# A change to a kernel

A Trainium2 kernel in raw Bass. Each change is traced through the code before it is run; then its result is given, and at the end why.

## The inputs

The reference program's inputs, by name, type and shape:

~~~text
x: float32 [8, 56, 128]
ctx_1024: float32 [8, 1500, 128]
g_xattn: float32 [1]
g_ffn: float32 [1]
L0_xattn_w_q: float32 [128, 1024]
L0_xattn_w_k: float32 [128, 1024]
L0_xattn_w_v: float32 [128, 1024]
L0_xattn_w_o: float32 [1024, 128]
L0_ffn_router_w: float32 [128, 14]
L0_ffn_rms_w: float32 [14, 128]
L0_ffn_w1: float32 [14, 128, 256]
L0_ffn_w2: float32 [14, 256, 128]
L0_ffn_rms_w_s: float32 [2, 128]
L0_ffn_w1_s: float32 [2, 128, 256]
L0_ffn_w2_s: float32 [2, 256, 128]
~~~

## The kernel

This version passes the check below. Parts that the changes do not touch are left out, as marked.

~~~python
from contextlib import ExitStack
import concourse.bass as bass
from concourse import mybir
FP32 = mybir.dt.float32
FP32R = mybir.dt.float32r
BF16 = mybir.dt.bfloat16
INT32 = mybir.dt.int32
ACT = mybir.ActivationFunctionType
ALU = mybir.AluOpType
AX = mybir.AxisListType
B, Q, D = 8, 56, 128
KEYS = 1500
HEADS, HEAD = 16, 64
INNER = HEADS * HEAD
ROUTED, SHARED, HIDDEN = 14, 2, 256
EXPERTS = ROUTED + SHARED
TOKENS = B * Q
P = 128
PAIRS = B // 2
ROWS = 2 * Q
SLOT = 64
BANK = 512
KC = 12
KP = KEYS // KC
CHUNKS = INNER // P
GROUPS = HEADS // 4
SCALE = HEAD ** -0.5
MASKED = -10000.0
LN_EPS = 1e-5
RMS_EPS = 1.1920929e-07
GATE_EPS = 1e-9
MASK_FACTOR = 25.0
SCORE_LIMIT = 4900.0
CTX_COLS = KEYS * D // P
GUARD_LIMIT = SCORE_LIMIT ** 2 / (2 * SCALE ** 2 * D * P)
def head_of(group, i):
    return 8 * (group // 2) + 2 * i + group % 2
RING_JOBS = (
# ... lines 39 to 45 left out
RING_BANKS = 4
WARM_PRODUCTS = 38
SPLIT_PRODUCTS = 4
LAST_PRODUCTS = 6
FIRST_PRODUCTS = 6
FOLD_PRODUCTS = 10
WHOLE = [0, 1, 2, EXPERTS - 1]
PARTED = [e for e in range(EXPERTS) if e not in WHOLE]
FULL_SLOTS = 8
PART_SLOTS = 4
SPREAD = 3
GATE_GROUPS = [(3, 4), (4, 5), (5, 7), (7, ROUTED)]
GATE_ROWS = 32
CTX_SLOTS = 4
AHEAD = 6
G_HEAD_STEPS = 4
G_BATCH_STEPS = 1 + HEADS * G_HEAD_STEPS
DVE_MIX = f"C{PAIRS - 1}.0.1"
SPLIT_JOBS = [j for j in RING_JOBS if j[0] in "AP"]
ACT_JOBS = [j for j in RING_JOBS if j in SPLIT_JOBS or (j[0] == "C" and j != DVE_MIX)
            or j in ("K15", "M0", "M1") or (j[0] == "K" and int(j[1:]) % 2 == 0)]
DVE_JOBS = [j for j in RING_JOBS if j in SPLIT_JOBS or j not in ACT_JOBS]
STACK = SLOT + Q
def build(nc, A, out):
    ctx = ExitStack()
    with ctx:
        def sb(name, shape, dt=FP32):
            return ctx.enter_context(nc.sbuf_tensor(name, shape, dt))
        def pb(name, shape, dt=FP32):
            return ctx.enter_context(nc.psum_tensor(name, shape, dt))
        def sem(name):
            return ctx.enter_context(nc.semaphore(name))
        wkq_space = sb("wkq_space", [P, 2 * INNER])
        wkq = wkq_space[:, :].rearrange("p (n w c d) -> p n w c d", n=2, w=2, c=CHUNKS // 2)
# ... lines 80 to 82 left out
        A_hi = sb("A_hi", [P, HEADS, D], FP32R)
        A_lo = sb("A_lo", [P, HEADS, D], FP32R)
        M = wkq_space[:, :].rearrange("p (h d) -> p h d", h=HEADS)
# ... lines 86 to 91 left out
        ctx_headT = sb("ctx_headT", [P, B * Q])
# ... lines 93 to 140 left out
        def first_weights(e):
            if e < SHARED or e in (6, 7):
                stage, place = stage_pair, e % 2
            elif e < 6:
                stage, place = first_stages[0], e - SHARED
            else:
                stage, place = first_stages[e // 4 - 1], e % 4
            return stage[:, place * HIDDEN:(place + 1) * HIDDEN]
        def second_weights(e):
            stage, place = second_stages[PARTED.index(e) // 4], PARTED.index(e) % 4
            return stage[:, place * HIDDEN:(place + 1) * HIDDEN]
# ... lines 152 to 180 left out
        gates = sb("gates", [ROWS, PAIRS, 2 * GATE_ROWS])
        def lay(space, at, rows, n):
            return space[0:rows, at:at + n]
        x1T = xnT[:, :, :].rearrange("p b q -> p (b q)")[:, 0:TOKENS]
        gatesT = ctx_head_space[0:ROUTED, 0:TOKENS]
        gates_parts = ctx_headT_hi[0:2 * GATE_ROWS, :]
        spread = ctx_headT_lo[0:2 * GATE_ROWS, 0:SPREAD * P].rearrange("p (n m) -> p n m", n=SPREAD)
        result = ctx_headT
        key_space = keyproj[:, :, :].rearrange("p h n -> p (h n)")
        prob_space = probs[:, :, :, :].rearrange("p s h k -> p (s h k)")
# ... lines 191 to 201 left out
        def parts(space, n):
            return [space[:, s * 2 * TOKENS:(s + 1) * 2 * TOKENS].rearrange("p (c n) -> p c n", c=2)
                    for s in range(n)]
        hidden_slots = key_space.rearrange("p (s c n) -> p s c n", s=FULL_SLOTS, c=2)
        hi_slots = (parts(A_hi[:, :, :].rearrange("p h d -> p (h d)"), 2)
                    + parts(ctx_hi_space, 1) + parts(probs_hi_space, 1))
        lo_slots = (parts(A_lo[:, :, :].rearrange("p h d -> p (h d)"), 2)
                    + parts(ctx_lo_space, 1) + parts(probs_lo_space, 1))
        def hidden(e):
            return hidden_slots[:, e % FULL_SLOTS, :, :]
        def hidden_part(slots, e):
            return slots[PARTED.index(e) % PART_SLOTS]
        g_max = sb("g_max", [Q, 1])
        g_sum = sb("g_sum", [Q, 1])
        g_inv = sb("g_inv", [Q, 1])
        gates_dram = nc.dram_tensor("gates_dram", [ROUTED, TOKENS], FP32, kind="Internal").ap()
        g_attn_dram = nc.dram_tensor("g_attn_dram", [TOKENS, D], FP32, kind="Internal").ap()
        ring = pb("ring", [P, RING_BANKS, BANK])
        score_ps = pb("score_ps", [P, 2, BANK])
        attn_ps = pb("attn_ps", [P, BANK])
        misc_ps = pb("misc_ps", [P, BANK])
        guard_rows = score_ps[0:1, 1, 0:2 * P]
        first_tiles = (PAIRS - 1) * ROWS
        h_parts = [(range(PAIRS - 1), slice(0, first_tiles), misc_ps),
                   ([PAIRS - 1], slice(first_tiles, TOKENS), attn_ps)]
        def logit_col(t):
            return first_tiles + t * ROUTED
        last_sums = [ring[:, n, 0:TOKENS // 2] for n in range(2)]
        out_sums = score_ps[:, 0, 0:TOKENS]
        gatesT_ps = score_ps[0:2 * GATE_ROWS, 1, 0:TOKENS]
        gate_banks = [misc_ps[:, 0:TOKENS], attn_ps[:, 0:TOKENS], score_ps[:, 1, 0:TOKENS]]
        x1T_ps = score_ps[:, 1, 0:TOKENS]
        halves = [slice(0, TOKENS // 2), slice(TOKENS // 2, TOKENS)]
        names = """wvo_loaded x_loaded ctx_head_loaded ctx_headT_loaded columns_loaded
            w1_shared_loaded w1_pair_loaded w2_shared_loaded w2_whole_loaded g_ctx_loaded
            ctx_headT_hi_ready ctx_headT_lo_ready
            ident_zero ident_ready causal_zero causal_slots causal_ready slots_zero moe_consts_ready
            ring_filled act_drained dve_drained vector_steps
            ln1_var_ready ln1_rstd_ready xn_ready tanh_ready
            scores_ready shifted_ready exp_ready probs_ready attn_done x1_ready
            squares_done guard_max_ready guard_rows_ready guard_ready
            probs_zero ctx_hi_ready ctx_lo_ready
            warm_ready table_loaded h_base_ready h_scale_ready g_h_scale_ready g_h_ready g_moment_steps
            g_hT_filled g_hT_hi_ready g_hT_ready ratio_square_ready
            ratio_ready h_ready hT_filled hT_ready hT_full_ready hT_hi_ready
            logits_filled logits_ready router_exp_ready
            w1_full_ready w1_hi_ready w1_scaled_ready w2_shared_scaled w2_hi_ready w2_split_ready
            hidden_filled hidden_ready hidden_gated hidden_hi_ready hidden_lo_ready
            x1T_filled x1T_ready gates_ready gatesT_filled gates_hi_ready gates_lo_ready gatesT_ready
            spread_ready gate_spread gates_stored
            expert_done half_done result_ready stored
            g_batch_ready g_ctxT_filled g_ctxT_ready g_A_ready
            g_key_filled g_key_ready g_score_filled g_max_ready g_exp_ready g_prob_ready
            g_probT_filled g_probT_ready g_mix_filled g_mix_ready g_out_filled g_vector_steps
            g_stored g_loaded g_x1_ready""".split()
        S = {n: sem(n) for n in names}
        wkq_loaded = [sem(f"wkq_loaded{n}") for n in range(2)]
        ctx_loaded = [sem(f"ctx_loaded{n}") for n in range(B // 2)]
        w1_loaded = [sem(f"w1_loaded{n}") for n in range(3)]
        w2_loaded = [sem(f"w2_loaded{n}") for n in range(3)]
        gates_loaded = [sem(f"gates_loaded{n}") for n in range(len(GATE_GROUPS))]
        def bank_of(job):
            return RING_JOBS.index(job) % RING_BANKS
        def evacuated(job):
            if job in DVE_JOBS:
                return S["dve_drained"], DVE_JOBS.index(job) + 1
            return S["act_drained"], ACT_JOBS.index(job) + 1
        def wait_bank_free(pe, job):
            n = RING_JOBS.index(job)
            if n >= RING_BANKS:
                pe.wait_ge(*evacuated(RING_JOBS[n - RING_BANKS]))
        def wait_filled(eng, job):
            eng.wait_ge(S["ring_filled"], RING_JOBS.index(job) + 1)
        def bank(job, cols=BANK, rows=P):
            return ring[0:rows, bank_of(job), 0:cols]
        def evacuation(job):
            kind = job.rstrip("0123456789.")
            if kind == "xnT":
                return [xnT[:, :, 0:Q]], bank(job, TOKENS).rearrange("p (b q) -> p b q", b=B)
            if kind in "AM":
                g = int(job[1:])
                return ([dst[:, 4 * g:4 * g + 4, :] for dst in {"A": (A_hi, A_lo), "M": (M,)}[kind]],
                        bank(job).rearrange("p (c d) -> p c d", c=4))
            if kind == "K":
                return [keyproj[:, int(job[1:]), :]], bank(job, B * Q)
            if kind == "P":
                g = int(job.split(".")[1])
                src = bank(job, rows=STACK).rearrange("p (c b s) -> p c b s", c=4, b=2)[:, :, :, 0:Q]
                return [dst[:, 4 * g:4 * g + 4, :].rearrange("p c (b q) -> p c b q", b=2)
                        for dst in (probs_hi, probs_lo)], src
            bb, odd = int(job.split(".")[1]), int(job.split(".")[2])
            return ([mixT[:, :, :].rearrange("p (c o) n -> p c o n", o=2)[:, :, odd, bb * Q:bb * Q + Q]],
                    bank(job, 8 * Q).rearrange("p (c q) -> p c q", c=8))
        block = ctx.enter_context(nc.Block())
        @block.sync
        def _(sp):
            def context(n):
                batches = slice(2 * n, 2 * n + 2)
                slots = slice(2 * n % CTX_SLOTS, 2 * n % CTX_SLOTS + 2)
                if 2 * n >= CTX_SLOTS:
                    sp.wait_ge(S["squares_done"], GROUPS + 2 * n + 2 - CTX_SLOTS)
                sp.dma_start(ctx_all[:, slots, :],
                             A["ctx_1024"][batches, :, :].rearrange("b k d -> b (k d)")
                             .rearrange("b (p c) -> p b c", p=P)).then_inc(ctx_loaded[n], 16)
            sp.dma_start(wkq[:, 0, :, :, :], A["wkq"][:, 0, :, :, :]).then_inc(wkq_loaded[0], 16)
            sp.dma_start(ctx_headT[:, :], A["ctx_headT"]).then_inc(S["ctx_headT_loaded"], 16)
            sp.dma_start(x_rows[:, :, :], A["x_rows"]).then_inc(S["x_loaded"], 16)
            sp.dma_start(wkq[:, 1, :, :, :], A["wkq"][:, 1, :, :, :]).then_inc(wkq_loaded[1], 16)
            sp.dma_start(columns[:, :], A["columns"]).then_inc(S["columns_loaded"], 16)
            sp.dma_start(ctx_head[:, :, :], A["ctx_head"]).then_inc(S["ctx_head_loaded"], 16)
            sp.dma_start(stage_pair[:, :], A["w1_shared"].rearrange("p e f -> p (e f)"))\
                .then_inc(S["w1_shared_loaded"], 16)
            sp.dma_start(wvo[:, :, :, :], A["wvo"]).then_inc(S["wvo_loaded"], 16)
            def first_four(n):
                e = (2, 8, 12)[n] - SHARED
                sp.dma_start(first_stages[n][:, :],
                             A["w1"][:, e:e + 4, :].rearrange("p e f -> p (e f)"))\
                    .then_inc(w1_loaded[n], 16)
            def second_four(n):
                e = PARTED[4 * n] - SHARED
                sp.dma_start(second_stages[n][:, :],
                             A["w2"][:, e:e + 4, :, :].rearrange("p e c d -> p (e c d)"))\
                    .then_inc(w2_loaded[n], 16)
            first_four(0)
            context(0)
            sp.wait_ge(S["ctx_lo_ready"], 1)
            first_four(1)
            sp.wait_ge(S["w1_scaled_ready"], SHARED)
            sp.dma_start(stage_pair[:, :], A["w1"][:, 6 - SHARED:8 - SHARED, :].rearrange("p e f -> p (e f)"))\
                .then_inc(S["w1_pair_loaded"], 16)
            context(1)
            sp.dma_start(w2_whole[:, 0:SHARED, :, :], A["w2_shared"]).then_inc(S["w2_shared_loaded"], 16)
            for n in (2, 3):
                sp.dma_start(w2_whole[:, n, :, :], A["w2"][:, WHOLE[n] - SHARED, :, :])\
                    .then_inc(S["w2_whole_loaded"], 16)
            wait_filled(sp, "M3")
            first_four(2)
            second_four(0)
            context(2)
            sp.wait_ge(S["w1_scaled_ready"], 12)
            second_four(1)
            context(3)
            sp.wait_ge(S["w1_scaled_ready"], EXPERTS)
            second_four(2)
            sp.wait_ge(S["gatesT_ready"], 1)
            sp.dma_start(gates_dram, gatesT).then_inc(S["gates_stored"], 16)
            sp.wait_ge(S["gates_stored"], 16)
            for n, (a, z) in enumerate(GATE_GROUPS):
                sp.dma_start(gate_tiles[:, a - SPREAD:z - SPREAD, :], gates_dram[a:z, :].partition_broadcast(P))\
                    .then_inc(gates_loaded[n], 16)
            for n, cols in enumerate(halves):
                sp.wait_ge(S["result_ready"], n + 1)
                sp.dma_start(out[:, cols], result[:, cols]).then_inc(S["stored"], 16)
            sp.wait_ge(S["stored"], 16 * len(halves))
        @block.gpsimd
        def _(pool):
# ... lines 358 to 369 left out
            for s in range(2):
                rows = mask[s * SLOT:(s + 1) * SLOT, :]
                nc.gpsimd.affine_select(out=rows, in_=rows, compare_op=ALU.is_ge, fill=MASKED / SCALE / MASK_FACTOR,
                                        base=0, pattern=[[-1, Q]], channel_multiplier=1)\
                    .then_inc(S["causal_slots"], 1)
# ... lines 375 to 390 left out
            def split_w1(experts):
                for e in experts:
# ... lines 393 to 398 left out
                    else:
                        pool.wait_ge(w1_loaded[0 if e < 6 else e // 4 - 1], 16)
                    nc.gpsimd.tensor_tensor(w1_full[:, :], first_weights(e),
                                            rms_cols[:, e:e + 1].to_broadcast([P, HIDDEN]), ALU.mult)\
# ... lines 403 to 410 left out
            def split_w2(experts):
                for e in experts:
                    n = PARTED.index(e)
                    weights = second_weights(e).rearrange("p (c d) -> p c d", c=2)
                    pool.wait_ge(w2_loaded[n // 4], 16)
                    nc.gpsimd.tensor_copy(w2_hi[:, n, :, :], weights)\
                        .then_inc(S["w2_hi_ready"], 1)
                    pool.wait_ge(S["w2_hi_ready"], n + 1)
                    nc.gpsimd.tensor_tensor(w2_lo[:, n, :, :], weights,
                                            w2_hi[:, n, :, :].bitcast(FP32), ALU.subtract)\
                        .then_inc(S["w2_split_ready"], 1)
            def second_scale(t):
                pool.wait_ge(S["h_base_ready"], t + 1)
                nc.gpsimd.tensor_tensor(h_scale[:, t:t + 1], h_base[:, t:t + 1],
                                        minus_half[:, 0:1], ALU.pow)\
                    .then_inc(S["h_scale_ready"], 1)
# ... lines 427 to 431 left out
            nc.gpsimd.tensor_tensor(ctx_lo[:, :, :], ctx_head[:, :, :],
                                    ctx_hi[:, :, :].bitcast(FP32), ALU.subtract)\
                .then_inc(S["ctx_lo_ready"], 1)
            pool.wait_ge(S["columns_loaded"], 16)
# ... lines 436 to 466 left out
        def _(pe):
            pe.wait_ge(S["warm_ready"], 1)
            def keep_warm(products, dst):
                for _n in range(products):
                    nc.tensor.matmul(dst, warm[:, :], warm[:, :], start=True, stop=True)
            keep_warm(WARM_PRODUCTS, misc_ps[:, 0:P])
            pe.wait_ge(S["ident_ready"], 1)
            def fold(n, kind, left, right):
                groups = (2 * n, 2 * n + 1)
                for g in groups:
                    wait_bank_free(pe, f"{kind}{g}")
                for i in range(4):
                    for g in groups:
                        rows = slice(HEAD * (g % 2), HEAD * (g % 2) + HEAD)
                        c = head_of(g, i) // 2
                        last = nc.tensor.matmul(ring[:, bank_of(f"{kind}{g}"), i * D:(i + 1) * D],
                                                left(rows, c), right(rows, c), start=True, stop=True)
                        if i == 3:
                            last.then_inc(S["ring_filled"], 1)
            def fold_last_keys():
                pe.wait_ge(wkq_loaded[1], 16)
                fold(1, "A", lambda rows, c: wkq[rows, 1, 0, c - 4, :],
                     lambda rows, c: wkq[rows, 1, 1, c - 4, :])
            def fold_values(n):
                if n == 0:
                    pe.wait_ge(S["wvo_loaded"], 16)
                fold(n, "M", lambda rows, c: wvT[rows, c, :], lambda rows, c: wo[rows, c, :])
            pe.wait_ge(wkq_loaded[0], 16)
            for g in range(2):
                for i in range(4):
                    rows = slice(HEAD * g, HEAD * g + HEAD)
                    c = head_of(g, i) // 2
                    last = nc.tensor.matmul(ring[:, bank_of(f"A{g}"), i * D:(i + 1) * D],
                                            wkq[rows, 0, 0, c, :], wkq[rows, 0, 1, c, :],
                                            start=True, stop=True)
                last.then_inc(S["ring_filled"], 1)
            keep_warm(FOLD_PRODUCTS, misc_ps[:, 0:P])
            def project_keys(s):
                job = f"K{s}"
                if s % 4 == 0:
                    pe.wait_ge(*evacuated(f"A{s // 4}"))
                if s == 0:
                    pe.wait_ge(S["ctx_headT_hi_ready"], 1)
                    pe.wait_ge(S["ctx_headT_lo_ready"], 1)
                wait_bank_free(pe, job)
                sums = ring[:, bank_of(job), 0:B * Q]
                nc.tensor.matmul(sums, A_hi[:, s, :], ctx_headT_hi[:, :], start=True, stop=False)
                nc.tensor.matmul(sums, A_hi[:, s, :], ctx_headT_lo[:, :], start=False, stop=False)
                nc.tensor.matmul(sums, A_lo[:, s, :], ctx_headT_hi[:, :], start=False, stop=True)\
                    .then_inc(S["ring_filled"], 1)
            for s in range(4):
                project_keys(s)
            fold_last_keys()
            for s in range(4, 8):
                project_keys(s)
            pe.wait_ge(S["xn_ready"], 1)
            wait_bank_free(pe, "xnT")
            for t in range(PAIRS):
                last = nc.tensor.transpose(ring[:, bank_of("xnT"), t * ROWS:(t + 1) * ROWS],
                                           xn_rows[:, t, :], ident[0:ROWS, 0:ROWS])
            last.then_inc(S["ring_filled"], 1)
# ... lines 528 to 551 left out
            def transpose_probs(t):
                for half in range(2):
# ... lines 554 to 556 left out
                    for i in range(4):
                        h = 8 * half + 2 * i
                        last = nc.tensor.transpose(
                            ring[:, bank_of(job), i * P:(i + 1) * P],
                            probs[:, t % 2, h:h + 2, :].rearrange("p h s -> p (h s)"), ident[:, :])
                    last.then_inc(S["ring_filled"], 1)
                    if t == 0:
                        keep_warm(FIRST_PRODUCTS, misc_ps[:, 0:P])
            def mix_context(t, bb):
                cols = slice(bb * Q, (bb + 1) * Q)
                for n, (weights, moving) in enumerate(((ctx_hi, probs_hi), (ctx_lo, probs_hi),
                                                       (ctx_hi, probs_lo))):
                    for half in range(2):
                        if bb == 0 and n == 0:
                            pe.wait_ge(S["act_drained"], ACT_JOBS.index(f"P{t}.{half}") + 1)
                        if bb == 0 and n == 2:
                            pe.wait_ge(S["dve_drained"], DVE_JOBS.index(f"P{t}.{half}") + 1)
                    for odd in range(2):
                        job = f"C{t}.{bb}.{odd}"
                        if n == 0:
                            wait_bank_free(pe, job)
                        rows = slice(odd * SLOT, odd * SLOT + Q)
                        last = nc.tensor.matmul(ring[:, bank_of(job), 0:8 * Q],
                                                weights[rows, 2 * t + bb, :], moving[rows, :, cols],
                                                start=(n == 0), stop=(n == 2))
                        if n == 2:
                            last.then_inc(S["ring_filled"], 1)
            def transpose_guard():
                pe.wait_ge(S["guard_max_ready"], 1)
                for k in range(2):
                    last = nc.tensor.transpose(guard_rows[:, k * P:(k + 1) * P],
                                               guard_max[:, k:k + 1], ident[:, :])
                last.then_inc(S["guard_rows_ready"], 1)
# ... lines 590 to 604 left out
            def transpose_rows(part, filled):
                tiles, cols, sums = h_parts[part]
                for t in tiles:
                    last = nc.tensor.transpose(sums[:, t * ROWS:(t + 1) * ROWS], h_rows[:, t, :],
                                               ident[0:ROWS, 0:ROWS])
                last.then_inc(filled, 1)
# ... lines 611 to 681 left out
            def router_logits(part):
                pe.wait_ge(S["hT_full_ready"], part + 1)
                for t in h_parts[part][0]:
                    last = nc.tensor.matmul(misc_ps[0:ROWS, logit_col(t):logit_col(t + 1)],
                                            hT[:, t * ROWS:(t + 1) * ROWS], router_w[:, :],
                                            start=True, stop=True)
                return last
            def hidden_products(e, cols=slice(0, TOKENS)):
                pe.wait_ge(S["w1_scaled_ready"], e + 1)
                for c in range(2):
                    hi, lo = (w[:, e, c * P:(c + 1) * P] for w in (w1_hi, w1_lo))
                    sums = ring[:, 2 * (e % 2) + c, cols]
                    nc.tensor.matmul(sums, hi, hT_hi[:, cols], start=True, stop=False)
                    nc.tensor.matmul(sums, hi, hT_lo[:, cols], start=False, stop=False)
                    last = nc.tensor.matmul(sums, lo, hT_hi[:, cols], start=False, stop=True)
                return last
            def next_hidden(e):
                pe.wait_ge(S["hidden_ready"], e - 1)
                hidden_products(e).then_inc(S["hidden_filled"], 1)
            def output_whole(e, sums, cols=slice(0, TOKENS)):
                if e < SHARED:
                    pe.wait_ge(S["w2_shared_scaled"], 1)
                    pe.wait_ge(S["hidden_ready"], e + 1)
                else:
                    pe.wait_ge(S["w2_whole_loaded"], 32)
                    pe.wait_ge(S["hidden_gated"], e - SHARED + 1)
                for c in range(2):
                    last = nc.tensor.matmul(sums, w2_whole[:, WHOLE.index(e), c, :],
                                            hidden(e)[:, c, cols], start=(e in (0, EXPERTS - 1) and c == 0),
                                            stop=(e == EXPERTS - 1 and c == 1))
                return last
            def output_parted(e, sums):
                n = PARTED.index(e)
                hi, lo = (hidden_part(slots, e) for slots in (hi_slots, lo_slots))
                pe.wait_ge(S["w2_split_ready"], n + 1)
                pe.wait_ge(S["hidden_hi_ready"], n + 1)
                for c in range(2):
                    nc.tensor.matmul(sums, w2_hi[:, n, c, :], hi[:, c, :], start=False, stop=False)
                    nc.tensor.matmul(sums, w2_lo[:, n, c, :], hi[:, c, :], start=False, stop=False)
                pe.wait_ge(S["hidden_lo_ready"], n + 1)
                for c in range(2):
                    last = nc.tensor.matmul(sums, w2_hi[:, n, c, :], lo[:, c, :],
                                            start=False, stop=(e == EXPERTS - 2 and c == 1))
                return last
            pe.wait_ge(S["hT_ready"], 1)
# ... lines 727 to 754 left out
            def spread_gates(n):
                nc.tensor.matmul(gate_banks[n], spread[:, n, :], gates_parts, start=True, stop=True)\
                    .then_inc(S["gate_spread"], 1)
            pe.wait_ge(S["spread_ready"], 1)
            pe.wait_ge(S["gates_hi_ready"], 1)
            pe.wait_ge(S["gates_lo_ready"], 1)
            for n in range(2):
                spread_gates(n)
            pe.wait_ge(S["gatesT_ready"], 1)
            spread_gates(2)
            next_hidden(6)
            output_whole(2, out_sums).then_inc(S["expert_done"], 1)
            next_hidden(7)
            for e in range(3, EXPERTS - 1):
                output_parted(e, out_sums).then_inc(S["expert_done"], 1)
                if e + AHEAD - 1 < EXPERTS:
                    next_hidden(e + AHEAD - 1)
            for n, cols in enumerate(halves):
                output_whole(EXPERTS - 1, last_sums[n], cols).then_inc(S["half_done"], 1)
        @block.scalar
        def _(act):
            act.wait_ge(S["warm_ready"], 1)
            nc.scalar.activation(table_probe[:, :], warm[0:1, 0:1], ACT.Exp)\
                .then_inc(S["table_loaded"], 1)
            def evacuate_own(jobs):
                for job in jobs:
                    if job in ACT_JOBS:
                        dst, src = evacuation(job)
                        wait_filled(act, job)
                        nc.scalar.activation(dst[0], src, ACT.Copy).then_inc(S["act_drained"], 1)
            def square_sum(n, column, src):
                if n:
                    act.wait_ge(S["squares_done"], n)
                rows, cols = src.shape[0], src.shape[1]
                nc.scalar.activation(square_junk[0:rows, 0:cols], src, ACT.Square,
                                     accum_out=guard_parts[0:rows, column:column + 1])\
                    .then_inc(S["squares_done"], 1)
            def context_squares(batches):
                for b in batches:
                    act.wait_ge(ctx_loaded[b // 2], 16)
                    square_sum(GROUPS + b, GROUPS + b, ctx_all[:, b % CTX_SLOTS, :])
            def softmax_exp(t, half):
                p = probs[:, t % 2, 8 * half:8 * half + 8, 0:Q]
                act.wait_ge(S["shifted_ready"], 2 * t + half + 1)
                nc.scalar.activation(p, p, ACT.Exp, scale=SCALE).then_inc(S["exp_ready"], 1)
            act.wait_ge(S["ctx_headT_loaded"], 16)
            nc.scalar.activation(ctx_headT_hi[:, :], ctx_headT[:, :], ACT.Copy)\
                .then_inc(S["ctx_headT_hi_ready"], 1)
            evacuate_own(["A0", "A1", "K0", "K2", "A2", "A3"])
            def fold_squares(g):
                act.wait_ge(*evacuated(f"A{g}"))
                square_sum(g, g, A_hi[:, 4 * g:4 * g + 4, :].rearrange("p h d -> p (h d)")
                           .bitcast(FP32))
            evacuate_own(["K4"])
            fold_squares(0)
            evacuate_own(["K6"])
            fold_squares(1)
            evacuate_own(["K8"])
            fold_squares(2)
            fold_squares(3)
            evacuate_own(["K10"])
            context_squares([0])
            evacuate_own(["K12"])
            softmax_exp(0, 0)
            evacuate_own(["K14", "K15", "M0", "M1"])
            act.wait_ge(S["columns_loaded"], 16)
            act.wait_ge(S["table_loaded"], 1)
            nc.scalar.activation(tanh_col[:, :], gate_col[:, :], ACT.Tanh).then_inc(S["tanh_ready"], 1)
            softmax_exp(0, 1)
            for t in range(PAIRS):
                evacuate_own([f"P{t}.{half}" for half in range(2)])
                if t == 0:
                    act.wait_ge(S["w1_scaled_ready"], 6)
                if t == PAIRS - 1:
                    context_squares([7])
                evacuate_own([f"C{t}.{bb}.{odd}" for bb in range(2) for odd in range(2)])
                for half in range(2):
                    if t + 1 < PAIRS:
                        softmax_exp(t + 1, half)
                context_squares([[1, 2], [3, 4], [5, 6], []][t])
            def round_rows(part, filled, ready):
                _tiles, cols, sums = h_parts[part]
                act.wait_ge(filled, part + 1)
                nc.scalar.activation(hT_hi[:, cols], sums[:, cols], ACT.Copy).then_inc(ready, 1)
            round_rows(0, S["hT_filled"], S["hT_hi_ready"])
            act.wait_ge(S["guard_ready"], 1)
            ok = act.value_load(guard_ok[0:1, 0:1], min_val=0, max_val=1)
            with act.If(ok < 1):
                with act.Fori(0, B) as b:
# ... lines 844 to 848 left out
                    nc.scalar.activation(g_ctxT.rearrange("p (k n) -> p k n", k=3),
                                         ring[:, 0:3, 0:4 * KP], ACT.Copy)\
                        .then_inc(S["g_ctxT_ready"], 1)
                    with act.Fori(0, HEADS) as h:
                        n = b * HEADS + h
                        act.wait_ge(S["g_key_filled"], n + 1)
                        nc.scalar.activation(g_key.rearrange("p (k n) -> p k n", k=3),
                                             ring[:, 0:3, 0:4 * KP], ACT.Copy)\
                            .then_inc(S["g_key_ready"], 1)
                        act.wait_ge(S["g_max_ready"], n + 1)
# ... lines 859 to 861 left out
                        nc.scalar.activation(g_probT[:, 0:8, :].rearrange("p c q -> p (c q)"),
                                             score_ps[0:KP, 0, 0:8 * Q], ACT.Copy)
                        nc.scalar.activation(g_probT[:, 8:KC, :].rearrange("p c q -> p (c q)"),
                                             score_ps[0:KP, 1, 0:(KC - 8) * Q], ACT.Copy)\
                            .then_inc(S["g_probT_ready"], 1)
                        act.wait_ge(S["g_mix_filled"], n + 1)
                        nc.scalar.activation(g_mixT[:, :], attn_ps[:, 0:Q], ACT.Copy)\
                            .then_inc(S["g_mix_ready"], 1)
                    act.wait_ge(S["g_vector_steps"], (b + 1) * G_BATCH_STEPS)
# ... lines 871 to 878 left out
            def copy_rows(part):
                _tiles, cols, sums = h_parts[part]
                act.wait_ge(S["hT_ready"], part + 1)
                nc.scalar.activation(hT[:, cols], sums[:, cols], ACT.Copy)\
                    .then_inc(S["hT_full_ready"], 1)
            act.wait_ge(S["table_loaded"], 1)
# ... lines 885 to 890 left out
            def silu(e):
                act.wait_ge(S["hidden_filled"], e + 1)
                if e >= FULL_SLOTS:
                    act.wait_ge(S["expert_done"], e - FULL_SLOTS + 1)
                nc.scalar.activation(hidden(e), ring[:, 2 * (e % 2):2 * (e % 2) + 2, 0:TOKENS],
                                     ACT.Silu).then_inc(S["hidden_ready"], 1)
            def round_hidden(e):
                n = PARTED.index(e)
                act.wait_ge(S["hidden_gated"], e - SHARED + 1)
                if n >= PART_SLOTS:
                    act.wait_ge(S["expert_done"], PARTED[n - PART_SLOTS] + 1)
                nc.scalar.activation(hidden_part(hi_slots, e), hidden(e), ACT.Copy)\
                    .then_inc(S["hidden_hi_ready"], 1)
            for e in range(2):
# ... lines 905 to 909 left out
            act.wait_ge(S["x1T_filled"], 1)
            nc.scalar.activation(x1T, x1T_ps, ACT.Copy).then_inc(S["x1T_ready"], 1)
            silu(3)
            silu(4)
            act.wait_ge(S["gatesT_filled"], 1)
            nc.scalar.activation(gates_parts, gatesT_ps, ACT.Copy).then_inc(S["gates_hi_ready"], 1)
            act.wait_ge(S["w2_split_ready"], 8)
            nc.scalar.activation(gatesT, gatesT_ps[0:ROUTED, :], ACT.Copy)\
                .then_inc(S["gatesT_ready"], 1)
            for e in range(5, 7):
# ... lines 920 to 929 left out
        def _(dve):
            steps = [0]
            def then_wait(instruction):
                steps[0] += 1
                instruction.then_inc(S["vector_steps"], 1)
                dve.wait_ge(S["vector_steps"], steps[0])
            def evacuate_own(jobs):
                for job in jobs:
                    if job in DVE_JOBS:
                        dst, src = evacuation(job)
                        if job in SPLIT_JOBS:
                            dve.wait_ge(S["act_drained"], ACT_JOBS.index(job) + 1)
                            nc.vector.tensor_tensor(dst[1], src, dst[0].bitcast(FP32), ALU.subtract)\
                                .then_inc(S["dve_drained"], 1)
                        else:
                            wait_filled(dve, job)
                            nc.vector.tensor_copy(dst[0], src).then_inc(S["dve_drained"], 1)
            def moments(rows):
                for t in range(PAIRS):
                    last = nc.vector.bn_stats(ln_stats[:, t, :], rows[:, t, :])
                then_wait(last)
                for t in range(PAIRS):
                    last = nc.vector.bn_aggr(ln_mv[:, t, :], ln_stats[:, t, :])
                then_wait(last)
            nc.vector.memset(warm[:, :], 0.0).then_inc(S["warm_ready"], 1)
            dve.wait_ge(S["ctx_headT_hi_ready"], 1)
            nc.vector.tensor_tensor(ctx_headT_lo[:, :], ctx_headT[:, :],
                                    ctx_headT_hi[:, :].bitcast(FP32), ALU.subtract)\
                .then_inc(S["ctx_headT_lo_ready"], 1)
            evacuate_own(["A0"])
            dve.wait_ge(S["x_loaded"], 16)
            moments(x_rows)
            nc.vector.tensor_scalar(ln_var[:, :], ln_mv[:, :, 1], LN_EPS, None, ALU.add)\
                .then_inc(S["ln1_var_ready"], 1)
            evacuate_own(["A1", "K1", "K3"])
            dve.wait_ge(S["ln1_rstd_ready"], 1)
            for t in range(PAIRS):
                last = nc.vector.tensor_scalar(xn_rows[:, t, :], x_rows[:, t, :], ln_mv[:, t, 0:1],
                                               ln_rstd[:, t:t + 1], ALU.subtract, ALU.mult)
            last.then_inc(S["xn_ready"], 1)
            dve.wait_ge(S["slots_zero"], 1)
            dve.wait_ge(S["probs_zero"], 1)
            def half_heads(half):
                return slice(8 * half, 8 * half + 8)
            def per_head(column, half):
                return column[:, half_heads(half)].unsqueeze(2).to_broadcast([P, 8, Q])
            def softmax_shift(t, halves=(0, 1)):
                sums = [score_ps[:, half, 0:8 * Q].rearrange("p (h k) -> p h k", h=8)
                        for half in range(2)]
                for half in halves:
                    dve.wait_ge(S["scores_ready"], 2 * t + half + 1)
                    last = nc.vector.tensor_reduce(row_max[:, half_heads(half)], sums[half], AX.X,
                                                   ALU.max)
                then_wait(last)
                if t >= 2:
                    dve.wait_ge(S["ring_filled"], RING_JOBS.index(f"P{t - 2}.1") + 1)
                for half in halves:
                    nc.vector.tensor_tensor(probs[:, t % 2, half_heads(half), 0:Q], sums[half],
                                            per_head(row_max, half), ALU.subtract)\
                        .then_inc(S["shifted_ready"], 1)
            def softmax_normalise(t, halves=(0, 1)):
                for half in halves:
                    dve.wait_ge(S["exp_ready"], 2 * t + half + 1)
                    last = nc.vector.tensor_reduce(row_sum[:, half_heads(half)],
                                                   probs[:, t % 2, half_heads(half), 0:Q], AX.X, ALU.add)
                then_wait(last)
                heads = slice(8 * halves[0], 8 * halves[-1] + 8)
                then_wait(nc.vector.reciprocal(row_inv[:, heads], row_sum[:, heads]))
                for half in halves:
                    p = probs[:, t % 2, half_heads(half), 0:Q]
                    nc.vector.tensor_tensor(p, p, per_head(row_inv, half), ALU.mult)\
                        .then_inc(S["probs_ready"], 1)
            def first_residual(t):
                dve.wait_ge(S["attn_done"], t + 1)
                nc.vector.scalar_tensor_tensor(out=x1[:, t, :], in0=attn_ps[0:ROWS, 0:D],
                                               scalar=tanh_col[0:ROWS, 0:1], in1=x_rows[:, t, :],
                                               op0=ALU.mult, op1=ALU.add)\
                    .then_inc(S["x1_ready"], 1)
            def second_moments(tiles, after_step=then_wait):
                for t in tiles:
                    last = nc.vector.bn_stats(ln_stats[:, t, :], x1[:, t, :])
                after_step(last)
                for t in tiles:
                    last = nc.vector.bn_aggr(ln_mv[:, t, :], ln_stats[:, t, :])
                after_step(last)
                cols = slice(tiles[0], tiles[-1] + 1)
                return nc.vector.tensor_scalar(h_base[:, cols], ln_mv[:, cols, 1],
                                               1.0 + RMS_EPS, LN_EPS * RMS_EPS, ALU.mult, ALU.add)
            def normalised(t):
                return nc.vector.tensor_scalar(h_rows[:, t, :], x1[:, t, :], ln_mv[:, t, 0:1],
                                               h_scale[:, t:t + 1], ALU.subtract, ALU.mult)
            def subtract_hi(part, hi_ready, ready):
                _tiles, cols, sums = h_parts[part]
                dve.wait_ge(hi_ready, part + 1)
                nc.vector.tensor_tensor(hT_lo[:, cols], sums[:, cols], hT_hi[:, cols].bitcast(FP32),
                                        ALU.subtract).then_inc(ready, 1)
            evacuate_own(["A2", "A3", "K5", "K7", "xnT", "K9"])
            softmax_shift(0, [0])
            evacuate_own(["K11", "K13"])
            softmax_normalise(0, [0])
            softmax_shift(0, [1])
            softmax_normalise(0, [1])
            evacuate_own(["M2", "M3"])
            dve.wait_ge(S["tanh_ready"], 1)
            for t in range(PAIRS):
                evacuate_own([f"P{t}.{half}" for half in range(2)])
                if t + 1 < PAIRS:
                    softmax_shift(t + 1, [0])
# ... lines 1038 to 1112 left out
                def g_then_wait(instruction):
                    g_steps[0] += 1
                    instruction.then_inc(S["g_moment_steps"], 1)
                    dve.wait_ge(S["g_moment_steps"], g_steps[0])
# ... lines 1117 to 1132 left out
            def wide(col):
                return col[:, :].unsqueeze(2).to_broadcast([ROWS, PAIRS, ROUTED])
# ... lines 1135 to 1192 left out
            def subtract_hidden(e):
                n = PARTED.index(e)
                dve.wait_ge(S["hidden_hi_ready"], n + 1)
                if n >= PART_SLOTS:
                    dve.wait_ge(S["expert_done"], PARTED[n - PART_SLOTS] + 1)
                nc.vector.tensor_tensor(hidden_part(lo_slots, e), hidden(e),
                                        hidden_part(hi_slots, e).bitcast(FP32), ALU.subtract)\
                    .then_inc(S["hidden_lo_ready"], 1)
# ... lines 1201 to 1213 left out
    def by_head(w):
        return w.reshape(D, CHUNKS, P).transpose(2, 1, 0)
    def by_chunk(w):
        return w.reshape(CHUNKS, P, D).transpose(1, 0, 2)
    def by_expert(w1):
        return w1.transpose(1, 0, 2)
    def by_expert_chunk(w2):
        return w2.reshape(-1, 2, P, D).transpose(2, 0, 1, 3)
    i = {name: np.asarray(a) for name, a in inputs.items()}
    head = i["ctx_1024"][:, :Q, :]
    rows = head.transpose(1, 0, 2)
# ... lines 1225 to 1240 left out
def kernel(**inputs):
# ... lines 1242 to 1247 left out
    for name, a in layouts(inputs).items():
        a = _np.ascontiguousarray(a)
        arrays[f"in_{name}_dram"] = a
        args[name] = nc.dram_tensor(f"in_{name}_dram", a.shape, _mybir.dt.from_np(a.dtype),
                                    kind="ExternalInput").ap()
    out = nc.dram_tensor("out_0_dram", (D, TOKENS), _mybir.dt.float32, kind="ExternalOutput").ap()
# ... lines 1254 to 1257 left out
~~~

## The check

Each version is built for the chip and then run in the instruction-level simulator with its race detector on. The run must end, and the outputs must be finite and agree with the reference within bounds. A version can fail by a data race, a semaphore race, a deadlock, NaN or inf, wrong values, a read of memory that it has not written, or a refusal by the build. The simulator fills memory that was never written with NaN and refuses most reads of bytes that still belong to an earlier tile. The race detector takes semaphore waits and drains, with what follows from them, as order. Queue order serves between TensorE's matmuls and transposes, except in the row-tile case below; on another engine it does not order a compute instruction's write after an earlier compute instruction's read, whatever the distance. It also counts as data races, when nothing orders them, two engines on one PSUM bank and 32-partition quadrant, reads included; two matmuls from different row tiles of one tiling mode into one bank and quadrant; and two Pool instructions in which different Q7 cores both read or both write the same 16 partitions, the cores being counted from each operand's start partition. A wait on an engine's compute instruction covers its earlier compute instructions. Most reads of SBUF or PSUM bytes last written under another tensor's name are refused, padding included.

## Change 1, to the kernel above

~~~diff
--- before.py
+++ after.py
@@ -239,6 +239,7 @@
             ring_filled act_drained dve_drained vector_steps
             ln1_var_ready ln1_rstd_ready xn_ready tanh_ready
             scores_ready shifted_ready exp_ready probs_ready attn_done x1_ready
+            first_filled first_hi_ready first_lo_ready
             squares_done guard_max_ready guard_rows_ready guard_ready
             probs_zero ctx_hi_ready ctx_lo_ready
             warm_ready table_loaded h_base_ready h_scale_ready g_h_scale_ready g_h_ready g_moment_steps
@@ -255,7 +256,8 @@
             g_probT_filled g_probT_ready g_mix_filled g_mix_ready g_out_filled g_vector_steps
             g_stored g_loaded g_x1_ready""".split()
         S = {n: sem(n) for n in names}
-        wkq_loaded = [sem(f"wkq_loaded{n}") for n in range(2)]
+        wkq_loaded = sem("wkq_loaded")
+        wkq_first_loaded = [sem(f"wkq_first_loaded{g}") for g in range(2)]
         ctx_loaded = [sem(f"ctx_loaded{n}") for n in range(B // 2)]
         w1_loaded = [sem(f"w1_loaded{n}") for n in range(3)]
         w2_loaded = [sem(f"w2_loaded{n}") for n in range(3)]
@@ -274,6 +276,7 @@
             eng.wait_ge(S["ring_filled"], RING_JOBS.index(job) + 1)
         def bank(job, cols=BANK, rows=P):
             return ring[0:rows, bank_of(job), 0:cols]
+        other_heads = bank("A0")[:, D:4 * D].rearrange("p (c d) -> p c d", c=3)
         def evacuation(job):
             kind = job.rstrip("0123456789.")
             if kind == "xnT":
@@ -303,10 +306,12 @@
                 sp.dma_start(ctx_all[:, slots, :],
                              A["ctx_1024"][batches, :, :].rearrange("b k d -> b (k d)")
                              .rearrange("b (p c) -> p b c", p=P)).then_inc(ctx_loaded[n], 16)
-            sp.dma_start(wkq[:, 0, :, :, :], A["wkq"][:, 0, :, :, :]).then_inc(wkq_loaded[0], 16)
-            sp.dma_start(ctx_headT[:, :], A["ctx_headT"]).then_inc(S["ctx_headT_loaded"], 16)
+            for g in range(2):
+                rows = slice(HEAD * g, HEAD * g + HEAD)
+                sp.dma_start(wkq[rows, 0, :, :, :], A["wkq"][rows, 0, :, :, :])\
+                    .then_inc(wkq_first_loaded[g], 16)
             sp.dma_start(x_rows[:, :, :], A["x_rows"]).then_inc(S["x_loaded"], 16)
-            sp.dma_start(wkq[:, 1, :, :, :], A["wkq"][:, 1, :, :, :]).then_inc(wkq_loaded[1], 16)
+            sp.dma_start(wkq[:, 1, :, :, :], A["wkq"][:, 1, :, :, :]).then_inc(wkq_loaded, 16)
             sp.dma_start(columns[:, :], A["columns"]).then_inc(S["columns_loaded"], 16)
             sp.dma_start(ctx_head[:, :, :], A["ctx_head"]).then_inc(S["ctx_head_loaded"], 16)
             sp.dma_start(stage_pair[:, :], A["w1_shared"].rearrange("p e f -> p (e f)"))\
@@ -484,28 +489,32 @@
                         if i == 3:
                             last.then_inc(S["ring_filled"], 1)
             def fold_last_keys():
-                pe.wait_ge(wkq_loaded[1], 16)
+                pe.wait_ge(wkq_loaded, 16)
                 fold(1, "A", lambda rows, c: wkq[rows, 1, 0, c - 4, :],
                      lambda rows, c: wkq[rows, 1, 1, c - 4, :])
             def fold_values(n):
                 if n == 0:
                     pe.wait_ge(S["wvo_loaded"], 16)
                 fold(n, "M", lambda rows, c: wvT[rows, c, :], lambda rows, c: wo[rows, c, :])
-            pe.wait_ge(wkq_loaded[0], 16)
             for g in range(2):
+                pe.wait_ge(wkq_first_loaded[g], 16)
                 for i in range(4):
                     rows = slice(HEAD * g, HEAD * g + HEAD)
                     c = head_of(g, i) // 2
                     last = nc.tensor.matmul(ring[:, bank_of(f"A{g}"), i * D:(i + 1) * D],
                                             wkq[rows, 0, 0, c, :], wkq[rows, 0, 1, c, :],
                                             start=True, stop=True)
+                    if g == 0 and i == 0:
+                        last.then_inc(S["first_filled"], 1)
                 last.then_inc(S["ring_filled"], 1)
             keep_warm(FOLD_PRODUCTS, misc_ps[:, 0:P])
             def project_keys(s):
                 job = f"K{s}"
-                if s % 4 == 0:
+                if s % 4 == 0 and s or s == 1:
                     pe.wait_ge(*evacuated(f"A{s // 4}"))
                 if s == 0:
+                    pe.wait_ge(S["first_hi_ready"], 1)
+                    pe.wait_ge(S["first_lo_ready"], 1)
                     pe.wait_ge(S["ctx_headT_hi_ready"], 1)
                     pe.wait_ge(S["ctx_headT_lo_ready"], 1)
                 wait_bank_free(pe, job)
@@ -773,6 +782,7 @@
                 output_whole(EXPERTS - 1, last_sums[n], cols).then_inc(S["half_done"], 1)
         @block.scalar
         def _(act):
+            act.dma_start(ctx_headT[:, :], A["ctx_headT"]).then_inc(S["ctx_headT_loaded"], 16)
             act.wait_ge(S["warm_ready"], 1)
             nc.scalar.activation(table_probe[:, :], warm[0:1, 0:1], ACT.Exp)\
                 .then_inc(S["table_loaded"], 1)
@@ -800,7 +810,12 @@
             act.wait_ge(S["ctx_headT_loaded"], 16)
             nc.scalar.activation(ctx_headT_hi[:, :], ctx_headT[:, :], ACT.Copy)\
                 .then_inc(S["ctx_headT_hi_ready"], 1)
-            evacuate_own(["A0", "A1", "K0", "K2", "A2", "A3"])
+            act.wait_ge(S["first_filled"], 1)
+            nc.scalar.activation(A_hi[:, 0, :], bank("A0", D), ACT.Copy)\
+                .then_inc(S["first_hi_ready"], 1)
+            wait_filled(act, "A0")
+            nc.scalar.activation(A_hi[:, 1:4, :], other_heads, ACT.Copy).then_inc(S["act_drained"], 1)
+            evacuate_own(["A1", "K0", "K2", "A2", "A3"])
             def fold_squares(g):
                 act.wait_ge(*evacuated(f"A{g}"))
                 square_sum(g, g, A_hi[:, 4 * g:4 * g + 4, :].rearrange("p h d -> p (h d)")
@@ -813,13 +828,13 @@
             fold_squares(2)
             fold_squares(3)
             evacuate_own(["K10"])
-            context_squares([0])
             evacuate_own(["K12"])
             softmax_exp(0, 0)
             evacuate_own(["K14", "K15", "M0", "M1"])
             act.wait_ge(S["columns_loaded"], 16)
             act.wait_ge(S["table_loaded"], 1)
             nc.scalar.activation(tanh_col[:, :], gate_col[:, :], ACT.Tanh).then_inc(S["tanh_ready"], 1)
+            context_squares([0])
             softmax_exp(0, 1)
             for t in range(PAIRS):
                 evacuate_own([f"P{t}.{half}" for half in range(2)])
@@ -956,7 +971,12 @@
             nc.vector.tensor_tensor(ctx_headT_lo[:, :], ctx_headT[:, :],
                                     ctx_headT_hi[:, :].bitcast(FP32), ALU.subtract)\
                 .then_inc(S["ctx_headT_lo_ready"], 1)
-            evacuate_own(["A0"])
+            dve.wait_ge(S["first_hi_ready"], 1)
+            nc.vector.tensor_tensor(A_lo[:, 0, :], bank("A0", D), A_hi[:, 0, :].bitcast(FP32),
+                                    ALU.subtract).then_inc(S["first_lo_ready"], 1)
+            dve.wait_ge(S["act_drained"], ACT_JOBS.index("A0") + 1)
+            nc.vector.tensor_tensor(A_lo[:, 1:4, :], other_heads, A_hi[:, 1:4, :].bitcast(FP32),
+                                    ALU.subtract).then_inc(S["dve_drained"], 1)
             dve.wait_ge(S["x_loaded"], 16)
             moments(x_rows)
             nc.vector.tensor_scalar(ln_var[:, :], ln_mv[:, :, 1], LN_EPS, None, ALU.add)\
~~~

### Trace

1. The diff in order.
   - `names` gains `first_filled`, `first_hi_ready` and `first_lo_ready`.
   - The list `wkq_loaded[2]` becomes one semaphore plus `wkq_first_loaded[0..1]`.
   - `other_heads` is a view of bank A0, columns 128:512, as 3 x 128.
   - Sync: the `wkq[:, 0]` load is split into partitions 0:64 and 64:128. The `ctx_headT` load leaves this queue.
   - PE: the loop over g waits per half. The product g=0, i=0 increments `first_filled`. `project_keys` moves the A0 wait from s=0 to s=1, and s=0 waits on the two first-head semaphores.
   - ACT: it issues the `ctx_headT` DMA. The A0 evacuation becomes head 0, then heads 1:4. `context_squares([0])` moves after the tanh.
   - DVE: the A0 low part is split the same way, with the increments on `first_lo_ready` and then `dve_drained`.

2. Loads. `wkq_first_loaded[g]` receives 16 from one DMA, and PE waits for 16. For g=0 the products read `wkq[0:64, 0, ...]`, the rows of the first DMA. For g=1 they read rows 64:128, the second. Each in-flight DMA has its own semaphore, so an early partial count cannot be mistaken. `fold_last_keys` waits `wkq_loaded` at 16, whose only increment is the `wkq[:, 1]` load. Every printed use of the old list was changed, so these counts hold.

3. `ctx_headT`. `act.dma_start(ctx_headT...)` increments by 16, and ACT waits `ctx_headT_loaded` at 16 before `ctx_headT_hi`. DVE reads `ctx_headT` after `ctx_headT_hi_ready`, which follows that wait. The later alias `result` is written at the end of the kernel, far behind these reads. A DMA issued from ACT is an ordinary hardware-generated one. No issue arises here.

4. Counts for A0. The first printed ACT evacuations are A0, A1, K0. ACT's heads 1:4 activation gives `act_drained` its first increment, and `evacuate_own(["A1", ...])` continues from there. DVE's heads 1:4 subtraction gives `dve_drained` its first increment. Head 0 increments neither. `evacuated("A0")` is `dve_drained` at 1, since A0 is in `SPLIT_JOBS`. A wait on DVE's second instruction also covers its first. So the totals match the former ones.

5. Could K0 read a head not yet written? It reads `A_hi[:, 0, :]` and `A_lo[:, 0, :]`. Those are written by the instructions carrying `first_hi_ready` and `first_lo_ready`, and both are awaited at s=0. K1 needs head 1. At s=1, `s % 4 == 0 and s or s == 1` is true, `s // 4` is 0, and PE waits for `dve_drained` at 1. At s=2 and 3 that wait is already behind. At s=4 the expression yields 4 and waits for A1. Those bytes are covered.

6. Does the early read of head 0 share a bank with running products? PE issues, for g=0:
   - i=0: columns 0:128 of `ring[:, bank_of("A0"), ...]`, with `last.then_inc(S["first_filled"], 1)`;
   - i=1, 2, 3: columns 128:256, 256:384 and 384:512 of the same bank, with no wait in between.
   ACT does `act.wait_ge(S["first_filled"], 1)` and then reads `bank("A0", D)`, which is columns 0:128 of that bank on all 128 partitions. The stationary operand `wkq[rows, 0, 0, c, :]` has 128 columns, so each product writes all four quadrants. The bytes differ, but the bank and quadrants are identical.

7. Is anything ordering ACT's read against i=1..3? `first_filled` reaches 1 when i=0 completes, which covers i=0 and earlier only. `wait_filled(act, "A0")` stands after the head 0 activation in ACT's stream. In the other direction, PE has no wait between i=0 and i=3: the only one in the loop is `pe.wait_ge(wkq_first_loaded[g], 16)`, at the top of g. ACT's earlier wait on `ctx_headT_loaded` says nothing of PE. A late `ctx_headT` could separate the two in time, but a load's duration is no ordering. The Trainium skill's page on PSUM states that a TensorE write and a ScalarE read on one bank and quadrant at once raise a collision even at disjoint columns, so guarding must be by bank. The check counts the same pair as a data race. This is a finding.

8. DVE after `first_hi_ready` reads `bank("A0", D)` for `A_lo[:, 0, :]`. Its waits are `ctx_headT_hi_ready` and `first_hi_ready`, neither of which covers i=1..3, since `first_hi_ready` follows only `first_filled`. So this is a second unordered pair against TensorE writes. ACT's heads 1:4 activation also reads the bank and waits only for `ring_filled`, with no wait for `first_lo_ready`. ACT and DVE reads of one bank and quadrant are therefore unordered too, and reads against reads count.

9. The second DVE subtraction waits `act_drained` at 1, so it follows ACT's heads 1:4 read. ACT next goes to bank A1. That pair is ordered.

10. Different row tiles: A0 products use rows 0:64 and A1 products rows 64:128, but A1 is the next group's job with its own `bank_of`. The job list is partly left out, so its exact position is not shown. That assignment is unchanged and the finding does not depend on it.

11. `context_squares([0])` moved. It calls `square_sum(4, 4, ...)`, which waits `squares_done` at 4, already given by the four `fold_squares`. The next is b=1 with n=5, which waits 5. Sync's `context(2)` waits for 4 + 2 = 6, met after batches 0 and 1. `context(0)` depends on nothing in ACT's later stream, so no cycle forms.

12. Operands: `A_hi` and `A_lo` slices are FP32R in SBUF, the sources are FP32 in PSUM, and each DVE instruction has only one PSUM tensor input. `other_heads` is [128, 3, 128], matching `A_hi[:, 1:4, :]`. Semaphores grow by 4. Nothing here suggests a refusal or a hang.

13. Weighing: values and counts look right, and no deadlock is traced. The bank conflict between products i=1..3 of A0 and ACT's read of head 0 is unordered on every schedule and comes near the start. The DVE read against the same products and the ACT/DVE reads come just after. The forecast is a data race through a PSUM bank conflict.

Verdict before the run: it fails with a data race (chance of passing: 3 in 100).

### Result

The version failed with a data race.

~~~text
PsumBankConflict: PSUM bank conflict (core 0): Activation READ(ring) and the earlier PE WRITE(ring) both use PSUM bank 0, partitions 0-31, and nothing orders them: the earlier instruction is PE instruction #42 and engine Activation is only synchronized with PE instructions through #39.
Prior Instruction I-357 :  PE Matmult out=[dt.float32@ring_set+384:[[2048, 128], [1, 128]]] in=[dt.float32@wkq_space_set+896:[[2048, 64], [1, 128]], dt.float32@wkq_space_set+384:[[2048, 64], [1, 128]]] start_tensor_calc=True stop_tensor_calc=True tile_size=(64, 128) tile_position=(0, 0)  update:S[ring_filled]++1
Current Instruction I-1176 : ACT Activation wait:S[first_filled]>=1 out=[dt.float32r@A_hi_set:[[2048, 128], [1, 128]]] in=[dt.float32@ring_set:[[2048, 128], [1, 128]], 0, 1, 0] func=ActivationFunctionType.Copy  update:S[first_hi_ready]++1
~~~

## Trying a fix

Steps 6 and 7 found this fault: ACT #1176 waits `first_filled` and reads ring bank 0, unordered against PE #42 (I-357, the product carrying `ring_filled`). Step 8's ACT/DVE read pair needs curing too. ACT needs `wait_filled` before head 0 and `first_lo_ready` before `other_heads`.

~~~diff
--- before.py
+++ after.py
@@ -240,5 +240,5 @@
             ln1_var_ready ln1_rstd_ready xn_ready tanh_ready
             scores_ready shifted_ready exp_ready probs_ready attn_done x1_ready
-            first_filled first_hi_ready first_lo_ready
+            first_hi_ready first_lo_ready
             squares_done guard_max_ready guard_rows_ready guard_ready
             probs_zero ctx_hi_ready ctx_lo_ready
@@ -505,6 +505,4 @@
                                             wkq[rows, 0, 0, c, :], wkq[rows, 0, 1, c, :],
                                             start=True, stop=True)
-                    if g == 0 and i == 0:
-                        last.then_inc(S["first_filled"], 1)
                 last.then_inc(S["ring_filled"], 1)
             keep_warm(FOLD_PRODUCTS, misc_ps[:, 0:P])
@@ -811,8 +809,8 @@
             nc.scalar.activation(ctx_headT_hi[:, :], ctx_headT[:, :], ACT.Copy)\
                 .then_inc(S["ctx_headT_hi_ready"], 1)
-            act.wait_ge(S["first_filled"], 1)
+            wait_filled(act, "A0")
             nc.scalar.activation(A_hi[:, 0, :], bank("A0", D), ACT.Copy)\
                 .then_inc(S["first_hi_ready"], 1)
-            wait_filled(act, "A0")
+            act.wait_ge(S["first_lo_ready"], 1)
             nc.scalar.activation(A_hi[:, 1:4, :], other_heads, ACT.Copy).then_inc(S["act_drained"], 1)
             evacuate_own(["A1", "K0", "K2", "A2", "A3"])
~~~

`ring_filled` at 1 covers all four A0 products, and DVE inherits that order through `first_hi_ready`. The bank then passes from ACT to DVE to ACT to DVE, each step awaited. DVE's head 0 subtraction needs nothing from ACT's later stream, so no cycle forms, and K0 still needs only head 0. The counts of `act_drained` and `dve_drained` stay. What remains is a left-out alias, perhaps `square_junk`, touched by the moved `context_squares([0])`; that is a small risk. Chance of passing: 86 in 100.

The patched version passed the check.

The run confirms the patch as a whole, not each hunk alone, and it was not run on a chip. The patch cures the reported fault: ACT's head 0 read now waits for the `ring_filled` increment that the last A0 product carries. The wait for `first_lo_ready` orders the ACT/DVE read pair. It gives up reading head 0 under products i=1..3, while K0 still follows head 0's evacuation. In the cause, "ACT #1176" is the message's `I-1176`, not a count on the engine. The `square_junk` alias was a guess at left-out lines.

## Why change 1 failed

The deciding rule, in the check's terms and on the Trainium skill's PSUM page, is that two engines on one bank and quadrant need ordering whatever the bytes, reads included. Before the change, `wait_filled(act, "A0")` preceded ACT's read, and DVE's wait on `act_drained` preceded its own.

A chip is exposed too. The skill page measured error 1004 and wrong reads on overlap, disjoint columns included.

The trace in hindsight. The forecast was right, and step 7 decided it.

Step 4 takes A0 as first in `ACT_JOBS` and `DVE_JOBS`, which rest on the partly unprinted `RING_JOBS`. The try's "`ring_filled` at 1" rests on the same list, with A0 as its first job. Bank 0 in the message fits this without proving it.

Step 8 named two more unordered pairs, and the message names neither. The code supports both, and the patched version has neither: DVE's head 0 read follows i=1..3 through `first_hi_ready`, and ACT's read of heads 1:4 waits for `first_lo_ready`.

To carry over. When a semaphore moves to an earlier matmul so that a reader can start sooner, check whether later matmuls write the same PSUM bank and quadrants with nothing ordering them against the reader, and whether two engines now read there unordered. Disjoint columns do not separate them.
